# Re-timing of the per-expert weight loads in the sync engine's program of the mixture stage

A Trainium2 kernel in raw Bass, reviewed for correctness before it was run.

## The reference

~~~python
import numpy as np
import jax
import jax.numpy as jnp
def _softmax(x, axis=-1):
    return jax.nn.softmax(x, axis=axis)
def _gelu(x):
    return jax.nn.gelu(x, approximate=True)
def _silu(x):
    return jax.nn.silu(x)
def _sigmoid(x):
    return jax.nn.sigmoid(x)
def _layernorm(x, axis=-1, eps=1e-05):
    m = jnp.mean(x, axis=axis, keepdims=True)
    v = jnp.var(x, axis=axis, keepdims=True)
    return (x - m) / jnp.sqrt(v + eps)
def _scatter_add(tgt, idx, src, axis=0):
    return tgt.at[idx].add(src)
def _segment_sum(src, seg, n):
    return jax.ops.segment_sum(src, seg, n)
kernel_name = 'mk_hybrid_d1_jaxref_r4_37da21'
def setup_inputs(seed: int=0):
    np.random.seed(seed)
    _w = jnp.asarray
    def _L0_attn_a_setup():
        import jax, jax.numpy as jnp
        import numpy as np
        HEADS = 8
        DIM_HEAD = 64
        SCALE = DIM_HEAD ** (-0.5)
        key = jax.random.key(seed)
        k1, k2, k3, k4 = jax.random.split(key, 4)
        B, N, C = (4, 4096, 256)
        x = jax.random.normal(k1, (B, N, C), dtype=jnp.float32)
        Wqkv = jax.random.normal(k2, (C, DIM_HEAD * 3), dtype=jnp.float32) * C ** (-0.5)
        Wout = jax.random.normal(k3, (DIM_HEAD, C), dtype=jnp.float32) * DIM_HEAD ** (-0.5)
        bout = jax.random.normal(k4, (C,), dtype=jnp.float32) * 0.01
        return {'x': x, 'Wqkv': Wqkv, 'Wout': Wout, 'bout': bout}
    _L0_attn_a_in = _L0_attn_a_setup()
    def _L0_attn_b_setup():
        import jax, jax.numpy as jnp
        import numpy as np
        B, T, C = (4, 512, 256)
        key = jax.random.key(seed)
        ks = jax.random.split(key, 9)
        s = 1.0 / np.sqrt(C)
        return {'x': jax.random.normal(ks[0], (B, T, C), dtype=jnp.float32), 'Wq': jax.random.uniform(ks[1], (C, C), jnp.float32, -s, s), 'bq': jax.random.uniform(ks[2], (C,), jnp.float32, -s, s), 'Wk': jax.random.uniform(ks[3], (C, C), jnp.float32, -s, s), 'bk': jax.random.uniform(ks[4], (C,), jnp.float32, -s, s), 'Wv': jax.random.uniform(ks[5], (C, C), jnp.float32, -s, s), 'bv': jax.random.uniform(ks[6], (C,), jnp.float32, -s, s), 'Wo': jax.random.uniform(ks[7], (C, C), jnp.float32, -s, s), 'bo': jax.random.uniform(ks[8], (C,), jnp.float32, -s, s)}
    _L0_attn_b_in = _L0_attn_b_setup()
    def _L0_ffn_setup():
        import jax, jax.numpy as jnp
        import numpy as np
        from jax.scipy.linalg import expm
        B, S, D, E, K, NROT = (2, 512, 256, 8, 2, 3)
        EPS = 1e-05
        def _gelu(x):
            return jax.nn.gelu(x, approximate=False)
        def _forward(x, ln_gamma, ln_beta, abel_w, abel_b, moe_gate_w, moe_gate_b, ew1, eb1, ew2, eb2, gens, gc_w, gc_b):
            residual = x
            mu = jnp.mean(x, axis=-1, keepdims=True)
            var = jnp.mean((x - mu) ** 2, axis=-1, keepdims=True)
            xn = (x - mu) * jax.lax.rsqrt(var + EPS) * ln_gamma + ln_beta
            abel_out = _gelu(xn @ abel_w + abel_b)
            logits = xn @ moe_gate_w + moe_gate_b
            topw, topi = jax.lax.top_k(logits, K)
            topw = jax.nn.softmax(topw, axis=-1)
            w_dense = jnp.sum(jax.nn.one_hot(topi, E, dtype=xn.dtype) * topw[..., None], axis=-2)
            h = _gelu(jnp.einsum('bsd,edh->ebsh', xn, ew1) + eb1[:, None, None, :])
            eo = jnp.einsum('ebsh,ehd->ebsd', h, ew2) + eb2[:, None, None, :]
            moe_out = jnp.einsum('ebsd,bse->bsd', eo, w_dense)
            for i in range(NROT):
                moe_out = moe_out @ expm(gens[i])
            combined = jnp.concatenate([abel_out, moe_out], axis=-1)
            gate = jax.nn.sigmoid(combined @ gc_w + gc_b)
            mixed = abel_out * (1.0 - gate) + moe_out * gate
            return residual + mixed
        key = jax.random.key(seed)
        ks = jax.random.split(key, 16)
        sc = 0.02
        x = jax.random.normal(ks[0], (B, S, D), jnp.float32)
        ln_gamma = 1.0 + sc * jax.random.normal(ks[1], (D,), jnp.float32)
        ln_beta = sc * jax.random.normal(ks[2], (D,), jnp.float32)
        abel_w = sc * jax.random.normal(ks[3], (D, D), jnp.float32)
        abel_b = sc * jax.random.normal(ks[4], (D,), jnp.float32)
        moe_gate_w = sc * jax.random.normal(ks[5], (D, E), jnp.float32)
        moe_gate_b = sc * jax.random.normal(ks[6], (E,), jnp.float32)
        ew1 = sc * jax.random.normal(ks[7], (E, D, 2 * D), jnp.float32)
        eb1 = sc * jax.random.normal(ks[8], (E, 2 * D), jnp.float32)
        ew2 = sc * jax.random.normal(ks[9], (E, 2 * D, D), jnp.float32)
        eb2 = sc * jax.random.normal(ks[10], (E, D), jnp.float32)
        g = sc * jax.random.normal(ks[11], (NROT, D, D), jnp.float32)
        gens = 0.5 * (g - jnp.swapaxes(g, -1, -2))
        gc_w = sc * jax.random.normal(ks[12], (2 * D, 1), jnp.float32)
        gc_b = sc * jax.random.normal(ks[13], (1,), jnp.float32)
        return dict(x=x, ln_gamma=ln_gamma, ln_beta=ln_beta, abel_w=abel_w, abel_b=abel_b, moe_gate_w=moe_gate_w, moe_gate_b=moe_gate_b, ew1=ew1, eb1=eb1, ew2=ew2, eb2=eb2, gens=gens, gc_w=gc_w, gc_b=gc_b)
    _L0_ffn_in = _L0_ffn_setup()
    _d = {'L0_attn_a_x': _L0_attn_a_in['x'], 'L0_attn_a_Wqkv': _L0_attn_a_in['Wqkv'], 'L0_attn_a_Wout': _L0_attn_a_in['Wout'], 'L0_attn_a_bout': _L0_attn_a_in['bout'], 'L0_attn_b_Wq': _L0_attn_b_in['Wq'], 'L0_attn_b_bq': _L0_attn_b_in['bq'], 'L0_attn_b_Wk': _L0_attn_b_in['Wk'], 'L0_attn_b_bk': _L0_attn_b_in['bk'], 'L0_attn_b_Wv': _L0_attn_b_in['Wv'], 'L0_attn_b_bv': _L0_attn_b_in['bv'], 'L0_attn_b_Wo': _L0_attn_b_in['Wo'], 'L0_attn_b_bo': _L0_attn_b_in['bo'], 'L0_ffn_ln_gamma': _L0_ffn_in['ln_gamma'], 'L0_ffn_ln_beta': _L0_ffn_in['ln_beta'], 'L0_ffn_abel_w': _L0_ffn_in['abel_w'], 'L0_ffn_abel_b': _L0_ffn_in['abel_b'], 'L0_ffn_moe_gate_w': _L0_ffn_in['moe_gate_w'], 'L0_ffn_moe_gate_b': _L0_ffn_in['moe_gate_b'], 'L0_ffn_ew1': _L0_ffn_in['ew1'], 'L0_ffn_eb1': _L0_ffn_in['eb1'], 'L0_ffn_ew2': _L0_ffn_in['ew2'], 'L0_ffn_eb2': _L0_ffn_in['eb2'], 'L0_ffn_gens': _L0_ffn_in['gens'], 'L0_ffn_gc_w': _L0_ffn_in['gc_w'], 'L0_ffn_gc_b': _L0_ffn_in['gc_b']}
    _x0 = _d['L0_attn_a_x']
    _d['L0_attn_a_x'] = jax.random.normal(jax.random.fold_in(jax.random.key(seed), 1), (2, 2048, 256), dtype=_x0.dtype)
    del _x0
    return _d
def reference(L0_attn_a_x, L0_attn_a_Wqkv, L0_attn_a_Wout, L0_attn_a_bout, L0_attn_b_Wq, L0_attn_b_bq, L0_attn_b_Wk, L0_attn_b_bk, L0_attn_b_Wv, L0_attn_b_bv, L0_attn_b_Wo, L0_attn_b_bo, L0_ffn_ln_gamma, L0_ffn_ln_beta, L0_ffn_abel_w, L0_ffn_abel_b, L0_ffn_moe_gate_w, L0_ffn_moe_gate_b, L0_ffn_ew1, L0_ffn_eb1, L0_ffn_ew2, L0_ffn_eb2, L0_ffn_gens, L0_ffn_gc_w, L0_ffn_gc_b):
    def _L0_attn_a_ref(x, Wqkv, Wout, bout):
        import jax, jax.numpy as jnp
        import numpy as np
        HEADS = 8
        DIM_HEAD = 64
        SCALE = DIM_HEAD ** (-0.5)
        B, N, C = x.shape
        h = HEADS
        d = DIM_HEAD // h
        qkv = x @ Wqkv
        q, k, v = jnp.split(qkv, 3, axis=-1)
        to_heads = lambda t: t.reshape(B, N, h, d).transpose(0, 2, 1, 3)
        q = to_heads(q) * SCALE
        k = jax.nn.softmax(to_heads(k), axis=-1)
        v = to_heads(v)
        context = jnp.einsum('bhnd,bhne->bhde', k, v)
        out = jnp.einsum('bhnd,bhde->bhne', q, context)
        out = out.transpose(0, 2, 1, 3).reshape(B, N, h * d)
        return out @ Wout + bout
    def _L0_attn_b_ref(x, Wq, bq, Wk, bk, Wv, bv, Wo, bo):
        import jax, jax.numpy as jnp
        import numpy as np
        B, T, C = (4, 512, 256)
        Bs, Ts, Cs = x.shape
        Q = x @ Wq.T + bq
        K = x @ Wk.T + bk
        V = x @ Wv.T + bv
        scale = 1.0 / jnp.sqrt(jnp.asarray(Cs, x.dtype))
        scores = jnp.einsum('btc,bsc->bts', Q, K) * scale
        causal = jnp.tril(jnp.ones((Ts, Ts), dtype=bool))[None]
        scores = jnp.where(causal, scores, jnp.asarray(-jnp.inf, x.dtype))
        w = jax.nn.softmax(scores, axis=-1)
        out = jnp.einsum('bts,bsc->btc', w, V)
        return out @ Wo.T + bo
    def _L0_ffn_ref(x, ln_gamma, ln_beta, abel_w, abel_b, moe_gate_w, moe_gate_b, ew1, eb1, ew2, eb2, gens, gc_w, gc_b):
        import jax, jax.numpy as jnp
        import numpy as np
        from jax.scipy.linalg import expm
        B, S, D, E, K, NROT = (2, 512, 256, 8, 2, 3)
        EPS = 1e-05
        def _gelu(x):
            return jax.nn.gelu(x, approximate=False)
        def _forward(x, ln_gamma, ln_beta, abel_w, abel_b, moe_gate_w, moe_gate_b, ew1, eb1, ew2, eb2, gens, gc_w, gc_b):
            residual = x
            mu = jnp.mean(x, axis=-1, keepdims=True)
            var = jnp.mean((x - mu) ** 2, axis=-1, keepdims=True)
            xn = (x - mu) * jax.lax.rsqrt(var + EPS) * ln_gamma + ln_beta
            abel_out = _gelu(xn @ abel_w + abel_b)
            logits = xn @ moe_gate_w + moe_gate_b
            topw, topi = jax.lax.top_k(logits, K)
            topw = jax.nn.softmax(topw, axis=-1)
            w_dense = jnp.sum(jax.nn.one_hot(topi, E, dtype=xn.dtype) * topw[..., None], axis=-2)
            h = _gelu(jnp.einsum('bsd,edh->ebsh', xn, ew1) + eb1[:, None, None, :])
            eo = jnp.einsum('ebsh,ehd->ebsd', h, ew2) + eb2[:, None, None, :]
            moe_out = jnp.einsum('ebsd,bse->bsd', eo, w_dense)
            for i in range(NROT):
                moe_out = moe_out @ expm(gens[i])
            combined = jnp.concatenate([abel_out, moe_out], axis=-1)
            gate = jax.nn.sigmoid(combined @ gc_w + gc_b)
            mixed = abel_out * (1.0 - gate) + moe_out * gate
            return residual + mixed
        return _forward(x, ln_gamma, ln_beta, abel_w, abel_b, moe_gate_w, moe_gate_b, ew1, eb1, ew2, eb2, gens, gc_w, gc_b)
    x = L0_attn_a_x
    x = x + _L0_attn_a_ref(_layernorm(x, axis=-1), L0_attn_a_Wqkv, L0_attn_a_Wout, L0_attn_a_bout)
    x = x + _L0_ffn_ref(_layernorm(x, axis=-1), L0_ffn_ln_gamma, L0_ffn_ln_beta, L0_ffn_abel_w, L0_ffn_abel_b, L0_ffn_moe_gate_w, L0_ffn_moe_gate_b, L0_ffn_ew1, L0_ffn_eb1, L0_ffn_ew2, L0_ffn_eb2, L0_ffn_gens, L0_ffn_gc_w, L0_ffn_gc_b)
    x = x + _L0_attn_b_ref(_layernorm(x, axis=-1), L0_attn_b_Wq, L0_attn_b_bq, L0_attn_b_Wk, L0_attn_b_bk, L0_attn_b_Wv, L0_attn_b_bv, L0_attn_b_Wo, L0_attn_b_bo)
    x = x + _L0_ffn_ref(_layernorm(x, axis=-1), L0_ffn_ln_gamma, L0_ffn_ln_beta, L0_ffn_abel_w, L0_ffn_abel_b, L0_ffn_moe_gate_w, L0_ffn_moe_gate_b, L0_ffn_ew1, L0_ffn_eb1, L0_ffn_ew2, L0_ffn_eb2, L0_ffn_gens, L0_ffn_gc_w, L0_ffn_gc_b)
    return x
_drawn_inputs = setup_inputs
def setup_inputs(seed=0):
    import zlib
    import numpy as np
    out = dict(_drawn_inputs(seed))
    spreads = {}
    factors = {'L0_attn_a_bout': 8.0,
     'L0_attn_b_Wq': 8.0,
     'L0_attn_b_bq': 8.0,
     'L0_attn_b_Wk': 8.0,
     'L0_attn_b_bk': 8.0,
     'L0_attn_b_Wv': 8.0,
     'L0_attn_b_bv': 8.0,
     'L0_attn_b_Wo': 8.0,
     'L0_attn_b_bo': 8.0,
     'L0_ffn_ln_gamma': 8.0,
     'L0_ffn_ln_beta': 8.0,
     'L0_ffn_abel_b': 8.0,
     'L0_ffn_moe_gate_w': 7.475,
     'L0_ffn_moe_gate_b': 8.0,
     'L0_ffn_ew1': 7.045,
     'L0_ffn_eb1': 8.0,
     'L0_ffn_ew2': 6.838,
     'L0_ffn_eb2': 8.0,
     'L0_ffn_gens': 8.0,
     'L0_ffn_gc_w': 8.0}
    for name, (base, spread) in spreads.items():
        noise = np.random.default_rng([zlib.crc32(name.encode()), seed]).standard_normal(out[name].shape)
        drawn = base * np.exp(spread * noise) if base else spread * noise
        out[name] = jnp.asarray(drawn.astype(out[name].dtype))
    for name, factor in factors.items():
        out[name] = (out[name] * factor).astype(out[name].dtype)
    return out
~~~

## The kernel before

This version passed the check below.

Parts that the change does not touch are left out, as marked.

~~~python
from contextlib import ExitStack
import concourse.bass as bass
from concourse import mybir
F32, F32R, BF16, I32 = mybir.dt.float32, mybir.dt.float32r, mybir.dt.bfloat16, mybir.dt.int32
ACT, ALU, AX = mybir.ActivationFunctionType, mybir.AluOpType, mybir.AxisListType
P = 128
EPS = 1e-5
BANK = 512
LOWEST = -3.0e38
def build(nc, d, out):
    B, N, C = d["L0_attn_a_x"].shape
    HD = d["L0_attn_a_Wout"].shape[0]
    E, _, H = d["L0_ffn_ew1"].shape
    NROT = d["L0_ffn_gens"].shape[0]
    HEADS = 8
    DH = HD // HEADS
    T = B * N
    NT = T // P
    BT = N // P
    KC = C // P
    HC = H // P
    GT = BANK // P
    NG = NT // GT
    SLOTS = 2 * T // P + E - 1
    REGION = T + P
    CW = C + 2
    WORK = 7168
    ROUTE = 669
    QROW = 32
    DUMPS = 4
    ctx = ExitStack()
    with ctx:
        def sb(name, shape, dt=F32):
            return ctx.enter_context(nc.sbuf_tensor(name, shape, dt))
        taken = []
        def sem(name):
            taken.append(nc.alloc_semaphore(name))
# ... lines 38 to 42 left out
        def under(name, shape, dt):
            with nc.sbuf_tensor(name, shape, dt) as t:
# ... lines 45 to 86 left out
        bank = ctx.enter_context(nc.psum_tensor("bank", [P, 8, BANK], F32))
        xg = nc.dram_tensor("slots_in", (E * REGION + P, CW), F32).ap()
        yg = nc.dram_tensor("results", (2 * T + 2 * P * DUMPS, CW), F32).ap()
        low1 = nc.dram_tensor("low1", (E, P, KC * H), F32).ap()
        low2 = nc.dram_tensor("low2", (E, P, HC * C), F32).ap()
        high2 = nc.dram_tensor("high2", (E, P, HC * C), F32).ap()
        xs_out = nc.dram_tensor("residual", (NG, P, GT * C), F32).ap()
        ab_out = nc.dram_tensor("dense", (NG, P, GT * C), F32).ap()
# ... lines 95 to 116 left out
        R = flat(xh)[:, 0:KC * C].rearrange("p (c j) -> p c j", c=KC)
# ... lines 118 to 127 left out
        def weights():
# ... lines 129 to 131 left out
            A = a.take(NROT, KC, C)
            AT = a.take(NROT, KC, C)
            X = a.take(NROT, KC, C)
# ... lines 135 to 176 left out
            POLY = 4
# ... lines 178 to 526 left out
        def context():
# ... lines 528 to 540 left out
            GB = NG // B
            fa = Arena(flat(xh)[:, KC * C:])
            HH = HC // 2
# ... lines 544 to 553 left out
            FY = (3, 7)
# ... lines 555 to 733 left out
        def mixture(r):
# ... lines 735 to 756 left out
            RING = 4
# ... lines 758 to 785 left out
            WEIGHTS = 48 if r == 1 else 32
            spilled = [s(f"spilled{k}") for k in range(4)]
            BACK = 32 * NG // 4
# ... lines 789 to 793 left out
            FIRST = 2 * RING - 1
            TURNS = (SLOTS - 1 - FIRST) // RING
            HALF = GT // 2
            assert GT == 4
            TAIL = FIRST + TURNS * RING
# ... lines 799 to 809 left out
            with nc.Block() as block:
                @block.vector
                def _(v):
# ... lines 813 to 864 left out
                        pos = lg[g % 2]
                        v.tensor_tensor(pos, ranks,
                                        ebase[:].unsqueeze(1).to_broadcast([P, GT, E]), ALU.add).then_inc(pos_ok, 1)
                        v.wait_ge(pos_ok, g + 1)
                        then(v.tensor_tensor(mine, oh[:, :, tiles(g), :], pos.unsqueeze(1).to_broadcast([P, 2, GT, E]), ALU.mult))
                        then(v.tensor_reduce(posf, mine, AX.X, ALU.add))
                        v.tensor_copy(slot[:, :, tiles(g)], posf).then_inc(slot_ok, 1)
                    def dense_gate(g):
                        v.wait_ge(gelu_ok, g + 1)
                        for t in range(g * GT, (g + 1) * GT):
                            after(v, zab_ok, t)
                            v.scalar_tensor_tensor(prod, ab[:, t, :], 1.0, gcw[:, 1, :], ALU.mult, ALU.mult,
                                                   accum_out=zab[:, t:t + 1]).then_inc(zab_ok, 1)
                    LATE = {NG // 2: (0,), NG // 2 + 1: (1,), NG // 2 + 2: (2, 3)}
                    assert NG == 8
                    then(v.memset(run[0], 0.0))
                    statistics(0)
                    statistics(1)
                    normalise(0)
                    statistics(2)
                    normalise(1)
                    statistics(3)
                    for g in range(NG):
                        choose(g)
                        if g == 0:
                            locate(g)
                        if g + 2 < NG:
                            normalise(g + 2)
                        if g + 4 < NG:
                            statistics(g + 4)
                        if g >= 1:
                            locate(g)
                        for h in LATE.get(g, ()):
                            dense_gate(h)
                    v.wait_ge(tot_ps, 1)
                    then(v.tensor_copy(total, bank[:, 6, 0:E]))
                    then(v.tensor_tensor(ends, total, ebase[:], ALU.add))
                    v.tensor_copy(tails, ends).then_inc(tails_ok, 1)
                    then(v.memset(ones, 1.0))
                    then(v.tensor_tensor(cmpn, cols(total, NT), steps[:].unsqueeze(1).to_broadcast([P, E, NT]), ALU.is_gt))
                    then(v.tensor_reduce(ntile, cmpn, AX.X, ALU.add))
                    then(v.tensor_tensor_scan(tincl, ones[:, 0:E], ntile, 0.0, ALU.mult, ALU.add))
                    sx = cols(sidx[:], E - 1)
                    then(v.tensor_tensor(cmpt, sx, tincl[:, 0:E - 1].unsqueeze(1).to_broadcast([P, SLOTS, E - 1]), ALU.is_ge))
                    then(v.tensor_reduce(texpf, cmpt, AX.X, ALU.add))
                    v.tensor_copy(texp, texpf).then_inc(texp_ok, 1)
                    then(v.tensor_tensor(weight, cmpt, ntile[:, 0:E - 1].unsqueeze(1).to_broadcast([P, SLOTS, E - 1]), ALU.mult))
                    then(v.tensor_reduce(row, weight, AX.X, ALU.add))
                    then(v.tensor_tensor(row, sidx[:], row, ALU.subtract))
                    then(v.tensor_scalar(tf, texpf, float(REGION), float(-E * REGION), ALU.mult, ALU.add))
                    then(v.scalar_tensor_tensor(row, row, float(P), tf, ALU.mult, ALU.add))
                    then(v.tensor_scalar(used, sidx[:], tincl[:, E - 1:E], None, ALU.is_lt))
                    then(v.tensor_tensor(row, row, used, ALU.mult))
                    then(v.tensor_scalar(row, row, float(E * REGION), None, ALU.add))
                    v.tensor_copy(trow, row).then_inc(texp_ok, 1)
                    v.tensor_scalar(done, tincl, 1.0, None, ALU.max).then_inc(texp_ok, 1)
                    v.wait_ge(ed_ok, 1)
                    then(v.tensor_scalar(wts[:, :, 0], dtop, 1.0, None, ALU.add))
                    then(v.reciprocal(wts[:, :, 0], wts[:, :, 0]))
                    then(v.tensor_tensor(wts[:, :, 1], dtop, wts[:, :, 0], ALU.mult))
                    for g in range(NG // 2, NG):
                        dense_gate(g)
                    v.wait_ge(zab_ok, NT)
                    def copy_x(j, k, turn):
                        v.wait_ge(xhigh_ok, j + 1)
                        after(v, up_ps, j - 1)
                        q = xrT[k % 2]
                        v.scalar_tensor_tensor(f32r(q[:, 1]), bank[:, k % 2, 0:C], 1.0, q[:, 0], ALU.add, ALU.subtract).then_inc(xrT_ok, 1)
                    def route_back(j, k, turn):
                        b = k % RING
                        after(v, y_st[b], 16 * turn)
                        e = texpf[:, j:j + 1] if isinstance(j, int) else texpf[:, bass.ds(j, 1)]
                        v.scalar_tensor_tensor(spot[b], xr[b][:, C + 1:], -2.0 * P * b, xr[b][:, C:C + 1], ALU.max, ALU.add
                                               ).then_inc(spot_ok, 1)
                        v.wait_ge(spot_ok, j + 1)
                        v.scalar_tensor_tensor(back[b], xr[b][:, C + 1:], e, spot[b], ALU.not_equal, ALU.add
                                               ).then_inc(back_ok, 1)
                    def gate_part(j, k):
                        v.wait_ge(y_ok, j + 1)
                        after(v, zy_ok, j)
                        y = yr[k % RING]
                        v.scalar_tensor_tensor(junk, y[:, 0:C], 1.0, gcw[:, 0, :], ALU.mult, ALU.mult,
                                               accum_out=y[:, C:C + 1]).then_inc(zy_ok, 1)
                    def step(j, k, turn):
                        if not is_last(j):
                            copy_x(j + 1, k + 1, turn)
                        v.wait_ge(hhigh_ok, j + 1)
                        after(v, dn_ps, j - 1)
                        q = hidT[k % 2]
                        v.tensor_tensor(f32r(q[:, 1]), bank[:, 4 + k % 2, :], q[:, 0], ALU.subtract).then_inc(hidT_ok, 1)
                        if not isinstance(j, int) or j >= 1:
                            gate_part(j - 1, k - 1)
                        if not is_last(j):
                            route_back(j + 1, k + 1, turn + (k + 1) // RING)
                    copy_x(0, 0, 0)
                    route_back(0, 0, 0)
                    over_tiles(v, step)
                    gate_part(SLOTS - 1, SLOTS - 1)
                    def small(ins):
                        nonlocal n
                        n += 1
                        ins.then_inc(dve, 1)
                    def results(g, t):
                        if 0 <= g < NG:
                            q, i = res[g % RING], g * GT + t
                            v.wait_ge(y2_ok, i + 1)
                            v.scalar_tensor_tensor(q[:, t, 0, 0:C], q[:, t, 0, 0:C], gw2[g % 2][:, t, 0:1], q[:, t, 1, 0:C],
                                                   ALU.mult, ALU.add).then_inc(y1_ok, 1)
                    def dense_part(g, h):
                        if g >= 0:
                            v.wait_ge(sab_ok, GT * g + HALF * (h + 1))
                            i = slice(g * GT + h * HALF, g * GT + (h + 1) * HALF)
                            v.tensor_tensor(xs[:, i, :], xs[:, i, :], ab[:, i, :], ALU.add).then_inc(xab_ok, 1)
                    def whole(g, h):
                        if g >= 0:
                            v.wait_ge(xab_ok, 2 * g + h + 1)
                            v.wait_ge(y1_ok, GT * g + HALF * (h + 1))
                            i = slice(g * GT + h * HALF, g * GT + (h + 1) * HALF)
                            o = xs[:, i, :]
                            v.tensor_tensor(o, o, res[g % RING][:, h * HALF:(h + 1) * HALF, 0, 0:C], ALU.add).then_inc(x2_ok, 1)
                    for g in range(NG + 2):
                        u = g % 2
                        if g < NG:
                            v.wait_ge(y_ld[g % RING], 16 * (g // RING + 1))
                            v.wait_ge(spilled[g % 4], BACK + 32 * (g // 4 + 1))
                            then(v.tensor_tensor(zz[u], res[g % RING][:, :, :, C], wts[:, tiles(g), :], ALU.mult))
                            small(v.tensor_reduce(z[u], zz[u], AX.X, ALU.add))
                            dense_part(g - 2, 0)
                            results(g - 1, 0)
                            v.wait_ge(dve, n)
                            small(v.scalar_tensor_tensor(z[u], z[u], gcb[:], zab[:, tiles(g)], ALU.add, ALU.add))
                            dense_part(g - 2, 1)
                            results(g - 1, 1)
                            v.wait_ge(dve, n)
                            v.tensor_scalar(z[u], z[u], -87.0, None, ALU.max).then_inc(z_ok, 1)
                            results(g - 1, 2)
                            results(g - 1, 3)
                            v.wait_ge(ez_ok, g + 1)
                            small(v.tensor_scalar(gate[u], z[u], 1.0, None, ALU.add))
                            whole(g - 2, 0)
                            v.wait_ge(dve, n)
                            small(v.reciprocal(gate[u], gate[u]))
                            whole(g - 2, 1)
                            v.wait_ge(dve, n)
                            after(v, sab_ok, GT * (g - 1))
                            v.tensor_tensor(gw2[u], wts[:, tiles(g), :], cols(gate[u], 2), ALU.mult).then_inc(gate_ok, 1)
                            v.tensor_tensor(shut[u], z[u], gate[u], ALU.mult).then_inc(gate_ok, 1)
                            v.wait_ge(gate_ok, 2 * (g + 1))
                        else:
                            for h in range(2):
                                dense_part(g - 2, h)
                            for t in range(GT):
                                results(g - 1, t)
                            for h in range(2):
                                whole(g - 2, h)
                @block.gpsimd
                def _(pool):
                    for g in range(4):
                        nrm.roots(pool, g)
                    for h in range(NG):
                        if h % 2 == 1 and h + 3 < NG:
                            nrm.roots(pool, h + 3, 2)
                        pool.wait_ge(rows_ok, 2 * (h + 1))
                        pool.wait_ge(slot_ok, h + 1)
                        for t in range(h * GT, (h + 1) * GT):
                            for k in range(2):
                                pool.indirect_dma_start(out=xg, out_offset=bass.IndirectOffsetOnAxis(ap=slot[:, k, t:t + 1], axis=0),
                                                        in_=xh[:, t, :], in_offset=None).then_inc(scat, 16)
                    pool.wait_ge(texp_ok, 2)
                    pool.wait_ge(padded, 16 * E)
                    pool.wait_ge(scat, 16 * 2 * NT)
                    def fetch(j):
                        at = pool.value_load(trow[0:1, j:j + 1], min_val=0, max_val=E * REGION)
                        pool.dma_start(xr[j % RING], xg[bass.ds(at, P), :]).then_inc(x_ld[j % RING], 16)
                    for j in range(RING):
                        fetch(j)
                    for j in range(SLOTS):
                        if j + RING < SLOTS:
                            pool.wait_ge(back_ok, j + 1)
                            fetch(j + RING)
                        pool.wait_ge(zy_ok, j + 1)
                        pool.wait_ge(back_ok, j + 1)
                        pool.indirect_dma_start(out=yg, out_offset=bass.IndirectOffsetOnAxis(ap=back[j % RING], axis=0),
                                                in_=yr[j % RING], in_offset=None).then_inc(y_st[j % RING], 16)
                @block.sync
                def _(sp):
                    def spill(g):
                        sp.wait_ge(res_ok, GT * (g + 1))
                        sp.dma_start(xs_out[g], xs[:, tiles(g), :].rearrange("p t c -> p (t c)")).then_inc(spilled[g % 4], 16)
                        sp.wait_ge(gelu_ok, g + 1)
                        sp.dma_start(ab_out[g], ab[:, tiles(g), :].rearrange("p t c -> p (t c)")).then_inc(spilled[g % 4], 16)
                    def fetch_weights(e):
                        after(sp, low_ld, WEIGHTS * e)
                        sp.wait_ge(spilled[e % 4], 32 * (e // 4 + 1))
                        sp.wait_ge(zab_ok, GT * (e + 1))
                        sp.dma_start(low1_in[:, e].rearrange("p c h -> p (c h)"), low1[e]).then_inc(low_ld, 16)
                        sp.dma_start(low2_in[:, e].rearrange("p h c -> p (h c)"), low2[e]).then_inc(low_ld, 16)
                        if r == 1:
                            sp.dma_start(ew2[:, :, e, :], high2[e].rearrange("p (h c) -> p h c", h=HC)).then_inc(low_ld, 16)
                    assert E == NG
                    EARLY = 2
                    for g in range(NG):
                        spill(g)
                        if 0 <= g - 3 < EARLY:
                            fetch_weights(g - 3)
                    sp.wait_ge(tails_ok, 1)
                    for e in range(E):
                        at = sp.value_load(tails[0:1, e:e + 1], min_val=e * REGION, max_val=e * REGION + T)
                        sp.dma_start(xg[bass.ds(at, P), :], zero[:]).then_inc(padded, 16)
                    sp.wait_ge(x_ld[RING - 1], 16)
                    for e in range(EARLY, E):
                        fetch_weights(e)
                    sp.wait_ge(texp_ok, 3)
                    for g in range(NG):
                        if g < E - 1:
                            sp.wait_ge(dn_ps, sp.value_load(done[0:1, g:g + 1], min_val=1, max_val=SLOTS))
                        else:
                            sp.wait_ge(dn_ps, SLOTS)
                        sp.wait_ge(spilled[g % 4], BACK + 32 * (g // 4))
                        for o, i in ((xs, xs_out), (ab, ab_out)):
                            sp.dma_start(o[:, tiles(g), :].rearrange("p t c -> p (t c)"), i[g]).then_inc(spilled[g % 4], 16)
                    for k in range(RING):
                        sp.wait_ge(y_st[k], 16 * len(range(k, SLOTS, RING)))
                    y = yg[0:2 * T, :].rearrange("(t p k) c -> p t (k c)", p=P, k=2)
                    for g in range(NG):
                        after(sp, x2_ok, 2 * (g - RING + 1))
                        sp.dma_start(res[g % RING].rearrange("p t k c -> p t (k c)"), y[:, tiles(g), :]).then_inc(y_ld[g % RING], 16)
                    if r == 1:
                        o = out.rearrange("b (n p) c -> p (b n) c", p=P)
                        for g in range(NG):
                            sp.wait_ge(x2_ok, 2 * (g + 1))
                            sp.dma_start(o[:, tiles(g), :], xs[:, tiles(g), :]).then_inc(o_st, 16)
                        sp.wait_ge(o_st, 16 * NG)
                @block.scalar
                def _(act):
                    for g in range(NG + 1):
                        if g < NG:
                            act.wait_ge(xT_ps, g + 1)
                            after(act, ab_ps, g - 1)
                            raised(act, xT[g % 2].rearrange("p c n -> p (c n)"), psum(2, 2)).then_inc(xT_ok, 1)
                            act.wait_ge(xh_ok, GT * (g + 1))
                            for t in range(GT):
                                act.activation(xs[:, g * GT + t, :], xs[:, g * GT + t, :], ACT.Identity, scale=c1[g % 2][:, t:t + 1],
                                               bias=nb[g % 2][:, 0, t:t + 1]).then_inc(res_ok, 1)
                            act.wait_ge(lg_ps, g + 1)
                            after(act, slot_ok, g - 1)
                            copy(act, lg[g % 2], logits).then_inc(lg_ok, 1)
                        if g >= 1:
                            act.wait_ge(ab_ps, g)
                            act.activation(ab[:, tiles(g - 1), :].rearrange("p t c -> p (t c)"), psum(4, 2), ACT.Gelu
                                           ).then_inc(gelu_ok, 1)
                    act.wait_ge(d_ok, NG)
                    act.activation(dtop, dtop, ACT.Exp).then_inc(ed_ok, 1)
                    def copy_y(j, k, turn):
                        act.wait_ge(dn_ps, j + 1)
                        after(act, y_st[k], 16 * turn)
                        copy(act, yr[k % RING][:, 0:C], bank[:, 6 + k % 2, 0:C]).then_inc(y_ok, 1)
                    def high_x(j, k):
                        act.wait_ge(xrT_ps, j + 1)
                        after(act, up_ps, j - 1)
                        raised(act, f32r(xrT[k % 2][:, 0]), bank[:, k % 2, 0:C]).then_inc(xhigh_ok, 1)
                    def step(j, k, turn):
                        act.wait_ge(up_ps, j + 1)
                        after(act, hidT_ps, j - 1)
                        act.activation(hid[k % 2], bank[:, 2 + k % 2, :], ACT.Gelu).then_inc(hid_ok, 1)
                        if not is_last(j):
                            high_x(j + 1, k + 1)
                        act.wait_ge(hidT_ps, j + 1)
                        after(act, dn_ps, j - 1)
                        copy(act, f32r(hidT[k % 2][:, 0]), bank[:, 4 + k % 2, :]).then_inc(hhigh_ok, 1)
                        if not isinstance(j, int) or j >= 1:
                            copy_y(j - 1, (k - 1) % RING, turn if k >= 1 else turn - 1)
                    high_x(0, 0)
                    over_tiles(act, step)
                    copy_y(SLOTS - 1, (SLOTS - 1) % RING, (SLOTS - 1) // RING)
                    for g in range(NG + 1):
                        h = g - 1
                        if g >= 1:
                            act.wait_ge(gate_ok, 2 * (h + 1))
                            for t in range(GT):
                                copy(act, res[h % RING][:, t, 1, 0:C], res[h % RING][:, t, 1, 0:C], gw2[h % 2][:, t, 1:2]).then_inc(y2_ok, 1)
                        if g < NG:
                            act.wait_ge(z_ok, g + 1)
                            act.activation(z[g % 2], z[g % 2], ACT.Exp, scale=-1.0).then_inc(ez_ok, 1)
                        if g >= 1:
                            for t in range(GT):
                                i = h * GT + t
                                copy(act, ab[:, i, :], ab[:, i, :], shut[h % 2][:, t:t + 1]).then_inc(sab_ok, 1)
                @block.tensor
                def _(pe):
                    def attend(g):
                        after(pe, x1_ok, 2 * g)
                        for t in range(GT):
                            last = pe.matmul(bank[:, t // 2, (t % 2) * C:(t % 2 + 1) * C],
                                             qT[:, (g * GT + t) * P:(g * GT + t + 1) * P], ctxm[:, g * B // NG, :],
                                             start=True, stop=True)
                        last.then_inc(att_ps, 1)
                    def turn(g):
                        pe.wait_ge(xh_ok, GT * (g + 1))
                        after(pe, xT_ok, g)
                        for c in range(KC):
                            for t in range(GT):
                                last = pe.transpose(bank[:, 2 + c, t * P:(t + 1) * P], xh[:, g * GT + t, c * P:(c + 1) * P], ident[:])
                        last.then_inc(xT_ps, 1)
                    def times(o, g, t, some):
                        for c in range(KC):
                            last = pe.matmul(o, xT[g % 2][:, c, t * P:(t + 1) * P], abw[:, c, some], start=(c == 0), stop=(c == KC - 1))
                        return last
                    def route(g):
                        pe.wait_ge(xT_ok, g + 1)
                        after(pe, lg_ok, g)
                        for t in range(GT):
                            last = times(logits[:, t, :], g, t, slice(C, C + E))
                        last.then_inc(lg_ps, 1)
                    def dense(g):
                        after(pe, gelu_ok, g)
                        for t in range(GT):
                            last = times(bank[:, 4 + t // 2, t % 2 * C:(t % 2 + 1) * C], g, t, slice(0, C))
                        last.then_inc(ab_ps, 1)
                    def rank(g):
                        pe.wait_ge(cnt_ok, g + 1)
                        after(pe, run_ok, g)
                        after(pe, pos_ok, g)
                        o = ranks
                        pe.matmul(o, tri[:], cnt[g % 2], start=True, stop=False, skip_group_check=True)
                        pe.matmul(o, onesb[:], run[g % 2].unsqueeze(1).to_broadcast([P, GT, E]), start=False, stop=False,
                                  skip_group_check=True)
                        for t in range(GT - 1):
                            m = GT - 1 - t
                            last = pe.matmul(o[:, t + 1:, :], onesb[:], cnt[g % 2][:, t:t + 1, :].to_broadcast([P, m, E]),
                                             start=False, stop=(t == GT - 2), skip_group_check=True)
                        last.then_inc(rank_ps, 1)
                    if r == 0:
                        attend(0)
                        attend(1)
                        attend(2)
                    for g in range(NG + 1):
                        if g < NG:
                            turn(g)
                        if r == 0 and g + 3 < NG:
                            attend(g + 3)
                        if g >= 2:
                            dense(g - 1)
                        if g == 1:
                            rank(0)
                        if g < NG:
                            route(g)
                        if g >= 2:
                            rank(g - 1)
                        if g == 1:
                            dense(0)
                    pe.wait_ge(run_ok, NG)
                    pe.wait_ge(lg_ok, NG)
                    pe.matmul(bank[:, 6, 0:E], onesb[:], run[NG % 2], start=True, stop=True).then_inc(tot_ps, 1)
                    pe.wait_ge(texp_ok, 1)
                    def expert(j):
                        return pe.value_load(texp[0:1, j:j + 1] if isinstance(j, int) else texp[0:1, bass.ds(j, 1)],
                                             min_val=0, max_val=E - 1)
                    def split(o, rows, chunks, high, low, stop):
                        for c in chunks:
                            hi, lo = (f32r(rows[:, q, c * P:(c + 1) * P]) for q in range(2))
                            pe.matmul(o, hi, f32r(high(c)), start=(c == 0), stop=False)
                            pe.matmul(o, hi, f32r(low(c)), start=False, stop=False)
                            last = pe.matmul(o, lo, f32r(high(c)), start=False, stop=(stop and c == chunks[-1]))
                        return last
                    def turn_x(j, k, turn):
                        pe.wait_ge(x_ld[k % RING], turn * 16 + 16)
                        after(pe, xrT_ok, j - 1)
                        for c in range(KC):
                            last = pe.transpose(bank[:, k % 2, c * P:(c + 1) * P], xr[k % RING][:, c * P:(c + 1) * P], ident[:])
                        last.then_inc(xrT_ps, 1)
                    def up(j, k, e, load):
                        pe.wait_ge(low_ld, e * WEIGHTS + WEIGHTS)
                        pe.wait_ge(xrT_ok, j + 1)
                        after(pe, hid_ok, j - 1)
                        o = bank[:, 2 + k % 2, :]
                        split(o, xrT[k % 2], range(KC), lambda c: ew1[:, c, bass.ds(e, 1), :], lambda c: low1_in[:, bass.ds(e, 1), c, :], True
                              ).then_inc(up_ps, 1)
                        return [expert(t) for t in load]
                    def turn_h(j, k):
                        pe.wait_ge(hid_ok, j + 1)
                        after(pe, hidT_ok, j - 1)
                        for c in range(HC):
                            last = pe.transpose(bank[:, 4 + k % 2, c * P:(c + 1) * P], hid[k % 2][:, c * P:(c + 1) * P], ident[:])
                        last.then_inc(hidT_ps, 1)
                    def down_first(j, k, e):
                        pe.wait_ge(hidT_ok, j + 1)
                        after(pe, y_ok, j - 1)
                        down_part(k, e, range(HC // 2))
                    def down_part(k, e, some):
                        o = bank[:, 6 + k % 2, 0:C]
                        split(o, hidT[k % 2], some, lambda c: ew2[:, c, bass.ds(e, 1), :], lambda c: low2_in[:, bass.ds(e, 1), c, :], False)
                    def down_second(j, k, e):
                        down_part(k, e, range(HC // 2, HC))
                        pe.matmul(bank[:, 6 + k % 2, 0:C], sel[:, bass.ds(e, 1), :], eb2p[:], start=False, stop=True).then_inc(dn_ps, 1)
                    kept = [pe.alloc_register(f"m{r}_expert{q}") for q in range(2)]
                    def run_tiles(run):
                        if isinstance(run[0][0], int) and run[0][0] == 0:
                            e, before = expert(0), None
                        else:
                            e, before = (pe.snap(q, min_val=0, max_val=E - 1) for q in kept)
                        for j, k, turn in run:
                            behind = before is not None
                            ahead = up(j, k, e, [] if is_last(j) else [j + 1])
                            if not is_last(j):
                                turn_x(j + 1, k + 1, turn + (k + 1) // RING)
                            if behind:
                                down_first(j - 1, k - 1, before)
                            turn_h(j, k)
                            if behind:
                                down_second(j - 1, k - 1, before)
# ... lines 1276 to 1284 left out
        def attention():
# ... lines 1286 to 1301 left out
            GB = NG // B
# ... lines 1303 to 1306 left out
            WA, WVO = range(2)
# ... lines 1308 to 1507 left out
_INS = ["L0_attn_a_x", "L0_attn_a_Wqkv", "L0_attn_a_Wout", "L0_attn_a_bout", "L0_attn_b_Wq", "L0_attn_b_bq",
# ... lines 1509 to 1512 left out
def kernel(**inputs):
# ... lines 1514 to 1519 left out
    for name in _INS:
        a = _np.ascontiguousarray(inputs[name])
        arrays[f"in_{name}_dram"] = a
        aps[name] = nc.dram_tensor(f"in_{name}_dram", a.shape, _mybir.dt.from_np(a.dtype), kind="ExternalInput").ap()
    shape = arrays["in_L0_attn_a_x_dram"].shape
    out = nc.dram_tensor("out_0_dram", shape, _mybir.dt.float32, kind="ExternalOutput").ap()
# ... lines 1526 to 1529 left out
~~~

## The change

The sync queue no longer mixes expert weight loads into the loop that spills `xs` and `ab` to DRAM. All eight groups spill first, and the padding rows go out next. Expert 0's weights are then fetched so that the first tile can start, and the other seven follow once the first ring of token tiles has arrived. The aim is to keep about 2 MB of weight traffic (about 3 MB at r=1) away from the spills and the routing scatters, with the arithmetic unchanged.

~~~diff
--- before.py
+++ after.py
@@ -1061,19 +1061,17 @@
                         sp.dma_start(low2_in[:, e].rearrange("p h c -> p (h c)"), low2[e]).then_inc(low_ld, 16)
                         if r == 1:
                             sp.dma_start(ew2[:, :, e, :], high2[e].rearrange("p (h c) -> p h c", h=HC)).then_inc(low_ld, 16)
                     assert E == NG
-                    EARLY = 2
                     for g in range(NG):
                         spill(g)
-                        if 0 <= g - 3 < EARLY:
-                            fetch_weights(g - 3)
                     sp.wait_ge(tails_ok, 1)
                     for e in range(E):
                         at = sp.value_load(tails[0:1, e:e + 1], min_val=e * REGION, max_val=e * REGION + T)
                         sp.dma_start(xg[bass.ds(at, P), :], zero[:]).then_inc(padded, 16)
+                    fetch_weights(0)
                     sp.wait_ge(x_ld[RING - 1], 16)
-                    for e in range(EARLY, E):
+                    for e in range(1, E):
                         fetch_weights(e)
                     sp.wait_ge(texp_ok, 3)
                     for g in range(NG):
                         if g < E - 1:
~~~

## The check

The check is the build for the chip, then a run in the instruction-level simulator with its race detector on. The run must end, and the outputs must be finite and agree with the reference within bounds. The ways it can end:

A. it passes
B. a data race: two accesses to the same memory (SBUF, PSUM or DRAM) that nothing orders, a PSUM bank conflict among them
C. a semaphore race: a wait that different increments can meet, or an increment or clear that is not ordered with a wait and can change what the wait sees
D. deadlock or hang: instructions wait on each other for ever, whether the build finds the cycle, the simulator stops, or the run times out
E. NaN or inf turns up in an output or on the way
F. wrong values: finite, but they differ from the reference by more than the check allows
G. a read of memory that was never written or still holds another tile's data, or an access out of bounds
H. the build refuses the kernel: no space, an operand or instruction that the hardware rules do not allow, or a check of the builder such as low-precision accumulation
I. the chip stops the program with an error

## The review, before the run

**Least trusted place: `spilled[e % 4]` for expert 0.**
- `fetch_weights(0)` overwrites the bytes of `xs` and `ab` group 0. It relies on `sp.wait_ge(spilled[e % 4], 32 * (e // 4 + 1))`, which is 32 on `spilled[0]`.
- Each spill adds 2 x 16, and groups 0 and 4 share that semaphore.
- In the old order the wait ran at g=3, before `spill(4)` was issued, so only group 0 could supply the 32.
- In the new order both spills have been issued and the count can reach 64. By count alone, `xs` of group 0 plus `xs` of group 4 could meet 32 while `ab` of group 0 is still being read.
- The Trainium skill's DMA page warns of this: completion is not FIFO per issuing engine, and each in-flight slot wants its own semaphore.

**What limits that risk.**
- The earlier version already had the same shape for experts 2 and 3. `spill(2)` and `spill(6)` were both issued before the wait for 32 on `spilled[2]`, and that version passed.
- Experts 1 to 3 now sit where 2 and 3 sat, after `sp.wait_ge(x_ld[RING - 1], 16)`. That wait follows `padded`, whose DMAs come after every spill on the same queue.
- Only expert 0 lacks this chain. Its wait comes after `gelu_ok >= 8` (inside `spill(7)`), `tails_ok` and eight pad DMAs.
- `spill(4)` was issued three groups earlier, and each spill DMA is 512 KB. In the simulated run `spilled[0]` should already read 64, with both group-0 reads long finished.
- A detector that lets partial completions of successive same-queue DMAs mix, yet accepts the `padded` chain, would still object here. That is the main way to fail.

**Other waits in `fetch_weights`.**
- `zab_ok >= GT * (e + 1)`: expert 0 needs 4, from `dense_gate(0)` at g=4 of the vector loop. Vector reaches it before `tails_ok`.
- Experts 4 to 7 need up to 32. Vector runs those gates before `copy_x(0, 0, 0)`, and their own waits are only on `gelu_ok` and earlier `zab_ok`.
- `low_ld`: `after(sp, low_ld, WEIGHTS * e)` still serialises experts. The increments are 32 each at r=0 and 48 at r=1, where there is a third DMA. PE's `e * WEIGHTS + WEIGHTS` remains unambiguous, and the experts still go 0 to 7, each once.
- `spilled` for e = 4..7 waits for 64, which is everything issued so far. The reload waits (`BACK + 32 * (g // 4)`, with `BACK` = 64) are unaffected.

**Deadlock.**
- `tails_ok` comes from vector after `tot_ps`. Neither vector nor PE waits on `low_ld` before that point.
- `fetch_weights(0)` stands after all `padded` DMAs, so it cannot hold pool's `padded` wait.
- `x_ld[3]` needs only `texp_ok`, `padded` and `scat`. The first four fetches do not need PE to have consumed a tile.
- PE blocks in `up` on `low_ld` until the needed expert arrives, and those fetches do not wait on PE. No cycle was found.

**Data hazards.**
- `low1_in[:, e]` holds KC*H = 1024 floats, the size of one group of `xs` (GT*C = 1024). `low2_in[:, e]` matches one group of `ab`. Each is guarded by the spill wait and by `zab_ok`.
- Moving a write later cannot overtake another `xs` or `ab` reader that the old position was already behind.
- At r=1 the reload of `ew2[:, :, e, :]` also moves later. Its readers in `down_part` follow `up`, which waits on `low_ld`.
- Spills 4 to 7 no longer wait behind weight loads. They still wait on `res_ok` and `gelu_ok`, so they read finished data.

**Build and numerics.** `EARLY` was local to the sync function and its uses shown are gone. Shapes, dtypes, PSUM banks and arithmetic do not change. PE may start later, which affects only time.

Chances: A 0.59, B 0.06, C 0.28, D 0.03, E 0.01, F 0.01, G 0.01, H 0.005, I 0.005.

Forecast: A.

## The result

The version failed with a semaphore race.

~~~text
SemaphoreRace: SP (I-4783) waits for semaphore $149 m0_spilled0 >= 32, which can be met by SP (I-4638) (incremented it to 16), SP (I-4640) (incremented it to 32) and also by SP (I-4654) (incremented it to 48), SP (I-4656) (incremented it to 64): on hardware the wait may pass after either.
~~~

## The repair

A later version passed the same check. Against the failing version:

~~~diff
--- before.py
+++ after.py
@@ -1049,20 +1049,20 @@
                 @block.sync
                 def _(sp):
                     def spill(g):
                         sp.wait_ge(res_ok, GT * (g + 1))
                         sp.dma_start(xs_out[g], xs[:, tiles(g), :].rearrange("p t c -> p (t c)")).then_inc(spilled[g % 4], 16)
                         sp.wait_ge(gelu_ok, g + 1)
                         sp.dma_start(ab_out[g], ab[:, tiles(g), :].rearrange("p t c -> p (t c)")).then_inc(spilled[g % 4], 16)
                     def fetch_weights(e):
                         after(sp, low_ld, WEIGHTS * e)
-                        sp.wait_ge(spilled[e % 4], 32 * (e // 4 + 1))
-                        sp.wait_ge(zab_ok, GT * (e + 1))
+                        sp.wait_ge(spilled[e % 4], BACK)
+                        sp.wait_ge(zab_ok, NT)
                         sp.dma_start(low1_in[:, e].rearrange("p c h -> p (c h)"), low1[e]).then_inc(low_ld, 16)
                         sp.dma_start(low2_in[:, e].rearrange("p h c -> p (h c)"), low2[e]).then_inc(low_ld, 16)
                         if r == 1:
                             sp.dma_start(ew2[:, :, e, :], high2[e].rearrange("p (h c) -> p h c", h=HC)).then_inc(low_ld, 16)
                     assert E == NG
                     for g in range(NG):
                         spill(g)
                     sp.wait_ge(tails_ok, 1)
                     for e in range(E):
~~~

## Why

**The fault.** The change moves `fetch_weights(0)` from inside the spill loop to after it. Its guard is `sp.wait_ge(spilled[e % 4], 32 * (e // 4 + 1))`, which for e = 0 is 32 on `spilled[0]`.

With T = 4096, NT is 32, GT is 4 and NG is 8. Each `spill(g)` adds 2 x 16 to `spilled[g % 4]`, so `spill(0)` and `spill(4)` share `spilled[0]`.

**Order before the change.** At g = 3 the loop ran `spill(3)` and then `fetch_weights(0)`. `spill(4)` had not been issued, so only `spill(0)` could supply the 32. At g = 4 the same held for `spilled[1]`: `spill(5)` was still to come.

**Order after the change.** All eight spills are issued first. Nothing before the wait in `fetch_weights(0)` waits on `spilled[0]`. Four increments of 16 are then issued and unconfirmed, and they are the tool's four: to 16 and 32 from `spill(0)`, to 48 and 64 from `spill(4)`. No other wait on `spilled[0]` asks for 32: expert 4 asks for 64, as does the first reload, and later waits ask for more. So I-4783 is expert 0's wait, and `m0` fits the pass r = 0.

The 16 of a 128-row DMA should be sixteen separate increments of one, one from each engine it runs on. The sum 32 can therefore mix finished shares of `spill(4)` with unfinished shares of `spill(0)`. The wait no longer says that group 0 has been read out.

**Why experts 1 to 3 are not named.** They also wait for 32 with two groups issued, and experts 2 and 3 did so in the version that passed. They stand behind `sp.wait_ge(x_ld[RING - 1], 16)`. That follows pool's `pool.wait_ge(padded, 16 * E)`, and the pad DMAs were issued after every spill. By the Trainium skill's page "DMA: Bandwidth & Descriptors", a semaphore increment lands only after all earlier writes of its SDMA engine. Spills and pads, with 128 rows each, should use all sixteen engines. The count should thus be settled at 64 there. That the detector reasons this way is an inference; it may also simply have stopped at its first finding.

**The repair.** The line that removes the race is `sp.wait_ge(spilled[e % 4], BACK)`. `BACK = 32 * NG // 4` is 64, the full sum of both spills on each semaphore. The next increments come from the reloads, later on SP. So 64 can be met only when all four spill DMAs have completed, and no subset can stand in. This is a cure. It adds no deadlock, since every spill is issued before any fetch in this order. For experts 4 to 7 the value was already 64; for 1 to 3 it rises from 32.

`sp.wait_ge(zab_ok, NT)` has no part in the reported race. `zab_ok` rises by one per vector instruction, each behind `after(v, zab_ok, t)`. The old `GT * (e + 1)` covers the dense gates of groups 0 to e. The new value makes experts 0 to 6 wait until all gates are done.

**Not settled.** No run has the first repair line alone, so its sufficiency is not run. Eight semaphores, one per group, would also separate the counts; not run. The lines that place `low1_in` and `low2_in` over `xs` and `ab` are left out; the guards and sizes suggest it.

## On a chip

Possibly: if the wait passes early, the weight load could overwrite bytes that a group 0 spill is still reading, and the reload would bring wrong values back; no run shows it. The Trainium skill's page "DMA: Bandwidth & Descriptors" reports stale data on trn2 from two in-flight DMAs sharing one semaphore, while its ring order per engine makes the harm less likely here.

## The review in hindsight

The review named the exact place and mechanism: expert 0, `spilled[0]`, the count that can reach 64, and the missing `padded` chain. It put 0.28 on C, yet forecast A.

The step that went wrong is "In the simulated run `spilled[0]` should already read 64, with both group-0 reads long finished." That closes an ordering question with an arrival time. A race detector asks which increments some ordered event has already confirmed, and the review had listed none for expert 0: `gelu_ok`, `tails_ok` and issuing pad DMAs confirm no spill completion.

The other support, "The earlier version already had the same shape for experts 2 and 3", was undone two bullets later by "Only expert 0 lacks this chain." The passing version therefore gave no evidence for expert 0.

The code also held the contrast. The reload loop puts `sp.wait_ge(spilled[g % 4], BACK + 32 * (g // 4))` before it reuses a semaphore; `spill` has no such wait, and for `spilled[0]` the old place of `fetch_weights(0)` had made one unnecessary. Reading those two loops side by side would have pointed to C.

## What to carry to other kernels

When a wait on a DMA semaphore is moved later, list every increment of that semaphore, from any engine, that is not ordered after the wait at its new place. If their sum exceeds the threshold, and the threshold and the shared semaphore stay as they are, something ordered must confirm the earlier DMAs first; elapsed time does not. Check whether the wait asks for the full cumulative count of all DMAs issued on the semaphore, or whether each one has its own. A neighbouring wait of the same shape that passed is no precedent unless the same ordering chain stands in front of both.
